# Graph phase: four rotating x_hi/x_lo split buffers with the feature splits moved a unit ahead on the scalar and gpsimd engines; deeper lag in the expert pipeline

A Trainium2 kernel in raw Bass, reviewed for correctness before it was run.

## The reference

~~~python
import numpy as np
import jax
import jax.numpy as jnp
def _softmax(x, axis=-1):
    return jax.nn.softmax(x, axis=axis)
def _gelu(x):
    return jax.nn.gelu(x, approximate=True)
def _silu(x):
    return jax.nn.silu(x)
def _sigmoid(x):
    return jax.nn.sigmoid(x)
def _layernorm(x, axis=-1, eps=1e-05):
    m = jnp.mean(x, axis=axis, keepdims=True)
    v = jnp.var(x, axis=axis, keepdims=True)
    return (x - m) / jnp.sqrt(v + eps)
def _scatter_add(tgt, idx, src, axis=0):
    return tgt.at[idx].add(src)
def _segment_sum(src, seg, n):
    return jax.ops.segment_sum(src, seg, n)
kernel_name = 'mk_adj_ffn_d1_adj_r2_8a59fe'
def setup_inputs(seed: int=0):
    np.random.seed(seed)
    _w = jnp.asarray
    def _rec_inputs():
        import jax
        import jax.numpy as jnp
        _gk = jax.random.key(seed)
        x = 7.22e-05 + 1 * jax.random.normal(jax.random.fold_in(_gk, 1), (8, 2048, 128), jnp.float32)
        _w = (1.0 + jnp.arange(2048, dtype=jnp.float32)) ** (-0.5)
        _w = _w / _w.mean()
        _pij = jnp.clip(0.00390625 * _w[:, None] * _w[None, :], 0.0, 1.0)
        _a = jax.random.uniform(jax.random.fold_in(_gk, 2), (2048, 2048)) < _pij
        _a = jnp.logical_or(_a, jnp.swapaxes(_a, -1, -2))
        _a = jnp.logical_or(_a, jnp.eye(2048, dtype=bool))
        _af = _a.astype(jnp.float32)
        _af = _af * jax.random.uniform(jax.random.fold_in(_gk, 3), (2048, 2048), jnp.float32, 0.05, 0.119748)
        adj = _af
        return (x, adj)
    x, adj = _rec_inputs()
    def _L0_gnn_setup():
        import jax, jax.numpy as jnp
        import numpy as np
        B, N, F_IN, F_OUT = (8, 2048, 128, 128)
        key = jax.random.key(seed)
        k1, k2, k3 = jax.random.split(key, 3)
        H = jax.random.normal(k1, (B, N, F_IN), dtype=jnp.float32)
        W = jax.random.normal(k2, (F_IN, F_OUT), dtype=jnp.float32) * (1.0 / np.sqrt(F_IN))
        A = jax.random.normal(k3, (N, N), dtype=jnp.float32) * (1.414 * np.sqrt(2.0 / (N + N)))
        return {'H': H, 'W': W, 'A': A}
    _L0_gnn_all = _L0_gnn_setup()
    _L0_gnn_in = {k: v for k, v in _L0_gnn_all.items() if k in ('W',)}
    del _L0_gnn_all
    def _L0_ffn_setup():
        import jax, jax.numpy as jnp
        import numpy as np
        NUM_EXPERTS = 8
        TOP_K = 2
        B, S, D = (8, 4096, 128)
        def _moe(tokens, router_w, w1, b1, w2, b2):
            N = tokens.shape[0]
            E = router_w.shape[0]
            logits = tokens.astype(jnp.float32) @ router_w.astype(jnp.float32).T
            probs = jax.nn.softmax(logits, axis=-1)
            rw, re = jax.lax.top_k(probs, TOP_K)
            if TOP_K > 1:
                rw = rw / jnp.maximum(rw.sum(-1, keepdims=True), 1e-12)
            rw = rw.astype(tokens.dtype)
            combine = jnp.zeros((N, E), tokens.dtype).at[jnp.arange(N)[:, None], re].set(rw)
            out = tokens
            for e in range(E):
                h = jax.nn.gelu(tokens @ w1[e] + b1[e], approximate=False)
                y = h @ w2[e] + b2[e]
                out = out + combine[:, e:e + 1] * y
            return out
        key = jax.random.key(seed)
        ks = jax.random.split(key, 4)
        scale = 1.0 / np.sqrt(D).astype(np.float32)
        return {'input_embeddings': jax.random.normal(ks[0], (B, S, D), jnp.float32), 'router_w': jax.random.normal(ks[1], (NUM_EXPERTS, D), jnp.float32) * scale, 'w1': jax.random.normal(ks[2], (NUM_EXPERTS, D, D), jnp.float32) * scale, 'b1': jnp.zeros((NUM_EXPERTS, D), jnp.float32), 'w2': jax.random.normal(ks[3], (NUM_EXPERTS, D, D), jnp.float32) * scale, 'b2': jnp.zeros((NUM_EXPERTS, D), jnp.float32)}
    _L0_ffn_all = _L0_ffn_setup()
    _L0_ffn_in = {k: v for k, v in _L0_ffn_all.items() if k in ('router_w', 'w1', 'b1', 'w2', 'b2')}
    del _L0_ffn_all
    return {'x': x, 'adj': adj, 'L0_gnn_W': _L0_gnn_in['W'], 'L0_ffn_router_w': _L0_ffn_in['router_w'], 'L0_ffn_w1': _L0_ffn_in['w1'], 'L0_ffn_b1': _L0_ffn_in['b1'], 'L0_ffn_w2': _L0_ffn_in['w2'], 'L0_ffn_b2': _L0_ffn_in['b2']}
def reference(x, adj, L0_gnn_W, L0_ffn_router_w, L0_ffn_w1, L0_ffn_b1, L0_ffn_w2, L0_ffn_b2):
    import jax
    import jax.numpy as jnp
    def _L0_gnn_ref(H, W, A):
        import jax, jax.numpy as jnp
        import numpy as np
        B, N, F_IN, F_OUT = (8, 2048, 128, 128)
        HW = jnp.einsum('bnf,fo->bno', H, W)
        A_norm = jax.nn.relu((A + A.T) * 0.5)
        D = jnp.sum(A_norm, axis=1)
        D_safe = jnp.where(D > 0, D, 1.0)
        d_inv_sqrt = jnp.where(D > 0, D_safe ** (-0.5), 0.0)
        DAD = d_inv_sqrt[:, None] * A_norm * d_inv_sqrt[None, :]
        L_norm = jnp.eye(N, dtype=H.dtype) - DAD
        out = jnp.einsum('nm,bmo->bno', L_norm, HW)
        return jax.nn.relu(out)
    def _L0_ffn_ref(input_embeddings, router_w, w1, b1, w2, b2):
        import jax, jax.numpy as jnp
        import numpy as np
        NUM_EXPERTS = 8
        TOP_K = 2
        B, S, D = (8, 4096, 128)
        def _moe(tokens, router_w, w1, b1, w2, b2):
            N = tokens.shape[0]
            E = router_w.shape[0]
            logits = tokens.astype(jnp.float32) @ router_w.astype(jnp.float32).T
            probs = jax.nn.softmax(logits, axis=-1)
            rw, re = jax.lax.top_k(probs, TOP_K)
            if TOP_K > 1:
                rw = rw / jnp.maximum(rw.sum(-1, keepdims=True), 1e-12)
            rw = rw.astype(tokens.dtype)
            combine = jnp.zeros((N, E), tokens.dtype).at[jnp.arange(N)[:, None], re].set(rw)
            out = tokens
            for e in range(E):
                h = jax.nn.gelu(tokens @ w1[e] + b1[e], approximate=False)
                y = h @ w2[e] + b2[e]
                out = out + combine[:, e:e + 1] * y
            return out
        b, s, d = input_embeddings.shape
        tokens = input_embeddings.reshape(b * s, d)
        return _moe(tokens, router_w, w1, b1, w2, b2).reshape(b, s, d)
    x = x + _L0_gnn_ref(_layernorm(x, axis=-1), L0_gnn_W, adj)
    x = x + _L0_ffn_ref(_layernorm(x, axis=-1), L0_ffn_router_w, L0_ffn_w1, L0_ffn_b1, L0_ffn_w2, L0_ffn_b2)
    return x
_drawn_inputs = setup_inputs
def setup_inputs(seed=0):
    import zlib
    import numpy as np
    out = dict(_drawn_inputs(seed))
    spreads = {'L0_ffn_b1': (0.0, 0.354), 'L0_ffn_b2': (0.0, 0.1)}
    factors = {}
    for name, (base, spread) in spreads.items():
        noise = np.random.default_rng([zlib.crc32(name.encode()), seed]).standard_normal(out[name].shape)
        drawn = base * np.exp(spread * noise) if base else spread * noise
        out[name] = jnp.asarray(drawn.astype(out[name].dtype))
    for name, factor in factors.items():
        out[name] = (out[name] * factor).astype(out[name].dtype)
    return out
~~~

## The kernel before

This version passed the check below.

Parts that the change does not touch are left out, as marked.

~~~python
import concourse.bass as bass
from concourse import mybir
from contextlib import ExitStack
FP32 = mybir.dt.float32
FP32R = mybir.dt.float32r
U32 = mybir.dt.uint32
ALU = mybir.AluOpType
ACT = mybir.ActivationFunctionType
AX = mybir.AxisListType
P = 128
class Plan:
    pass
def gnn_moe_kernel(nc, x, adj, gnn_w, router_w, w1, b1, w2, b2, out):
    B, N, D = x.shape
    E = router_w.shape[0]
    MB = N // P
    CW = 512
    NC = N // CW
    Q = CW // P
    U = NC * B
    PAIRS = B // 2
    v = Plan()
# ... lines 23 to 26 left out
    v.s_dram = nc.dram_tensor("s_scratch", (NC, P, MB, CW), FP32, kind="Internal").ap()
    v.xn_dram = nc.dram_tensor("xn_scratch", (B, P, MB, D), FP32, kind="Internal").ap()
    v.z_dram = nc.dram_tensor("z_scratch", (U, P, 2, CW), FP32, kind="Internal").ap()
    v.c_dram = nc.dram_tensor("c_scratch", (U, 2 * E, CW), FP32, kind="Internal").ap()
    v.res_dram = nc.dram_tensor("res_scratch", (U, P, CW), FP32, kind="Internal").ap()
    ctx = ExitStack()
    with ctx:
# ... lines 34 to 42 left out
            c[0] += size
            return t
        def sem(name):
            return ctx.enter_context(nc.semaphore(name))
        v.banks = [ctx.enter_context(nc.psum_tensor(f"bank{i}", [P, 512], FP32)) for i in range(8)]
        v.ident = sb("ident", [P, P], FP32)
        v.ones = sb("ones", [P, P], FP32)
        v.neg_half = sb("neg_half", [P, MB], FP32)
        v.iota_e = sb("iota_e", [P, Q, E], FP32)
        v.gnn_w_sb = sb("gnn_w_sb", [P, P], FP32)
        v.rwt_sb = sb("rwt_sb", [P, E], FP32)
        v.b1_sb = sb("b1_sb", [P, E], FP32)
        v.d_row = sb("d_row", [P, N], FP32)
        v.d_col = sb("d_col", [P, 2 * MB], FP32)
        base = cursor[0]
        at = [base]
        v.low = [sb(f"low{i}", [P, N], FP32, at) for i in range(3)]
        v.up = [sb(f"up{i}", [P, MB - 1, P], FP32, at) for i in range(3)]
        v.total = [sb(f"total{i}", [P, CW], FP32, at) for i in range(4)]
        v.s_low = [sb(f"s_low{i}", [P, N], FP32, at) for i in range(2)]
        v.s_up = [sb(f"s_up{i}", [P, MB - 1, P], FP32, at) for i in range(2)]
        v.deg_low = sb("deg_low", [P, MB, NC], FP32, at)
        v.deg_up = sb("deg_up", [P, MB, MB], FP32, at)
        v.deg_parts = sb("deg_parts", [P, 2, MB], FP32, at)
        v.deg = sb("deg", [P, MB], FP32, at)
        v.deg_pos = sb("deg_pos", [P, MB], FP32, at)
        v.deg_safe = sb("deg_safe", [P, MB], FP32, at)
        v.deg_root = sb("deg_root", [P, MB], FP32, at)
        v.d_inv = sb("d_inv", [P, MB], FP32, at)
        v.diag_d = sb("diag_d", [P, Q, P], FP32, at)
        v.x_in = [sb(f"x_in{i}", [P, MB, P], FP32, at) for i in range(2)]
        v.xn_out = [sb(f"xn_out{i}", [P, MB, P], FP32, at) for i in range(2)]
        v.stats0 = sb("stats0", [P, MB, 6], FP32, at)
        v.mv0 = [sb(f"mv0{i}", [P, MB, 2], FP32, at) for i in range(2)]
        v.var_eps0 = sb("var_eps0", [P, MB], FP32, at)
        v.rstd0 = sb("rstd0", [P, MB], FP32, at)
        assert at[0] <= limit, at
        at = [base]
        v.l_hi = [sb(f"l_hi{i}", [P, MB, CW], FP32R, at) for i in range(2)]
        v.l_lo = [sb(f"l_lo{i}", [P, MB, CW], FP32R, at) for i in range(2)]
        v.s_st = sb("s_st", [P, Q, CW], FP32, at)
        v.xn_in = [sb(f"xn_in{i}", [P, MB // 2, P], FP32, at) for i in range(2)]
        v.x_hi = [sb(f"x_hi{i}", [P, MB // 2, P], FP32R, at) for i in range(2)]
        v.x_lo = [sb(f"x_lo{i}", [P, MB // 2, P], FP32R, at) for i in range(2)]
        v.x_res = sb("x_res", [P, Q, P], FP32, at)
        v.y_t = sb("y_t", [P, CW], FP32, at)
        v.x1 = sb("x1", [P, Q, P], FP32, at)
        v.z = sb("z", [P, Q, P], FP32, at)
        v.res = sb("res", [P, Q, P], FP32, at)
        v.z_t = sb("z_t", [P, CW], FP32, at)
        v.z_hl = sb("z_hl", [P, 2, CW], FP32R, at)
        v.stats = sb("stats", [P, Q, 6], FP32, at)
        v.mv = sb("mv", [P, Q, 2], FP32, at)
        v.var_eps = sb("var_eps", [P, Q], FP32, at)
        v.rstd = sb("rstd", [P, Q], FP32, at)
        v.logits = sb("logits", [P, Q, E], FP32, at)
        v.top_val = sb("top_val", [P, Q, 8], FP32, at)
        v.top_idx = sb("top_idx", [P, Q, 8], U32, at)
        v.top_idx_f = sb("top_idx_f", [P, Q, 2], FP32, at)
        v.shifted = sb("shifted", [P, Q, E], FP32, at)
        v.expo = sb("expo", [P, Q, E], FP32, at)
        v.is_1st = sb("is_1st", [P, Q, E], FP32, at)
        v.is_2nd = sb("is_2nd", [P, Q, E], FP32, at)
        v.is_top = sb("is_top", [P, Q, E], FP32, at)
        v.picked = sb("picked", [P, Q, E], FP32, at)
        v.sum_all = sb("sum_all", [P, Q], FP32, at)
        v.sum_top = sb("sum_top", [P, Q], FP32, at)
        v.guarded = sb("guarded", [P, Q], FP32, at)
        v.inv_top = sb("inv_top", [P, Q], FP32, at)
        v.gate = sb("gate", [P, Q, E], FP32, at)
        v.gate_hl = sb("gate_hl", [P, Q, 2 * E], FP32, at)
        v.gate_t = sb("gate_t", [2 * E, CW], FP32, at)
        assert at[0] <= limit, at
        at = [base]
        v.w_raw = sb("w_raw", [P, 2, E, P], FP32, at)
        v.b2_raw = sb("b2_raw", [P, P], FP32, at)
        v.pick_raw = sb("pick_raw", [P, E, P], FP32, at)
        v.w1_hi = sb("w1_hi", [P, E, P], FP32R, at)
        v.w1_lo = sb("w1_lo", [P, E, P], FP32R, at)
        v.w2_hi = sb("w2_hi", [P, E, P], FP32R, at)
        v.w2_lo = sb("w2_lo", [P, E, P], FP32R, at)
        v.b2_hi = sb("b2_hi", [P, P], FP32R, at)
        v.b2_lo = sb("b2_lo", [P, P], FP32R, at)
        v.pick = sb("pick", [P, E, P], FP32R, at)
        v.z_e = [sb(f"z_e{i}", [P, 2, CW], FP32R, at) for i in range(2)]
        v.c_e = [sb(f"c_e{i}", [P, CW], FP32R, at) for i in range(2)]
        v.c_zero = sb("c_zero", [P, CW], FP32, at)
        v.r_e = [sb(f"r_e{i}", [P, CW], FP32, at) for i in range(2)]
        R = v.R = 4
# ... lines 132 to 141 left out
def build_setup(nc, sem, v):
    B, N, D, E, MB, CW, NC, Q = v.B, v.N, v.D, v.E, v.MB, v.CW, v.NC, v.Q
# ... lines 144 to 174 left out
    LNB = 4
    with nc.Block() as block:
# ... lines 177 to 198 left out
        @block.gpsimd
        def _(pool):
            pool.memset(ident[:, :], 0.0).then_inc(consts_made, 1)
            pool.memset(ones[:, :], 1.0).then_inc(consts_made, 1)
            pool.memset(v.neg_half[:, :], -0.5).then_inc(consts_made, 1)
            for e in range(E):
                pool.memset(v.iota_e[:, :, e:e + 1], float(e)).then_inc(consts_made, 1)
            pool.wait_ge(consts_made, 3 + E)
            pool.affine_select(out=ident[:, :], in_=ident[:, :], compare_op=ALU.not_equal, fill=1.0,
                               base=0, pattern=[[-1, P]], channel_multiplier=1).then_inc(consts_made, 1)
            pool.wait_ge(deg_ready, 6)
            pool.tensor_tensor(out=v.deg_root[:, :], in0=v.deg_safe[:, :], in1=v.neg_half[:, :],
                               op=ALU.pow).then_inc(root_ready, 1)
            with pool.Fori(0, B) as b:
                pool.wait_ge(ln_var, b + 1)
                pool.tensor_tensor(out=v.rstd0[:, :], in0=v.var_eps0[:, :], in1=v.neg_half[:, :],
                                   op=ALU.pow).then_inc(ln_rstd, 1)
        @block.scalar
        def _(act):
# ... lines 218 to 248 left out
            for c in range(NC):
                act.wait_ge(d_spread, c + 1)
                act.activation(v.d_row[:, c * CW:(c + 1) * CW], v.banks[4 + c % 2][:, :], ACT.Copy).then_inc(d_row_ready, 1)
            for s in range(2):
                act.wait_ge(low_out[s], 16 * sum(1 + (kk % Q != Q - 1 and kk >= Q) for kk in range(s, MB, 2)))
# ... lines 254 to 278 left out
        def _(dve):
# ... lines 280 to 311 left out
            dve.wait_ge(deg_ready, 7)
            for half in range(2):
                dve.tensor_scalar(v.d_col[:, half * MB:(half + 1) * MB], v.d_inv[:, :], -0.5, None, ALU.mult).then_inc(deg_ready, 1)
            for c in range(NC):
                if c:
# ... lines 317 to 320 left out
            def normalise(h, s):
# ... lines 322 to 332 left out
                for m in range(MB):
                    last = dve.tensor_scalar(v.xn_out[s][:, m, :], v.x_in[s][:, m, :], v.mv0[0][:, m, 0:1],
                                             v.rstd0[:, m:m + 1], ALU.subtract, ALU.mult)
                last.then_inc(xn_made, 1)
            for s in range(2):
# ... lines 338 to 342 left out
def wait(eng, semaphore, n):
    if not isinstance(n, int) or n > 0:
        eng.wait_ge(semaphore, n)
def build_graph(nc, sem, v):
    B, E, MB, CW, NC, Q, U, PAIRS = v.B, v.E, v.MB, v.CW, v.NC, v.Q, v.U, v.PAIRS
    ident = v.ident
    HB = MB // 2
    acc = [v.banks[0], v.banks[1]]
    ps_w, ps_z, ps_r, ps_c = v.banks[2], v.banks[3], v.banks[4], v.banks[5]
    xn_loaded = [sem(f"xn_loaded{i}") for i in range(2)]
    x_hi_done = sem("x_hi_done")
    x_lo_done = sem("x_lo_done")
    half_used = sem("half_used")
    s_loaded = sem("s_loaded")
    l_scaled = sem("l_scaled")
# ... lines 358 to 386 left out
    ROUTE_STEPS = 8
# ... lines 388 to 391 left out
            end = PAIRS - (c == NC - 1)
            with eng.Fori(1, end) as p:
                for s in range(2):
                    body(c, p, s, 2 * p + (B * c + s), False)
        for s in range(2):
            body(NC - 1, PAIRS - 1, s, U - 2 + s, s == 1)
    with nc.Block() as block:
        @block.sync
        def _(sp):
            def load_s(c, r):
                first = (r + c) % NC * Q
                wait(sp, l_lo_done, NC * c + r)
                sp.dma_start(v.s_st[:, :, :], v.s_dram[c][:, first:first + Q, :]).then_inc(s_loaded, 16)
            def load_x(c, b, u, half):
                wait(sp, x_lo_done, 2 * u + half - 1)
                for i in range(2):
                    g = (c + 2 * half + i) % NC
                    sp.dma_start(v.xn_in[half][:, i * Q:(i + 1) * Q, :],
                                 v.xn_dram[b, :, g * Q:(g + 1) * Q, :]
                                 ).then_inc(xn_loaded[half], 16)
            load_s(0, 0)
            load_x(0, 0, 0, 0)
            load_s(0, 1)
            load_s(0, 2)
            load_x(0, 0, 0, 1)
            load_s(0, 3)
            for c, b in ((c, b) for c in range(NC) for b in range(B)):
                u = B * c + b
                if u:
                    load_x(c, b, u, 0)
                    load_x(c, b, u, 1)
                wait(sp, x1_done, u)
                sp.dma_start(v.x_res[:, :, :],
                             v.x[b, c * CW:(c + 1) * CW, :].rearrange("(q p) f -> p q f", p=P)
                             ).then_inc(x_res_in, 16)
                if b % 2 == 0 and c + 1 < NC:
                    load_s(c + 1, b // 2)
        @block.tensor
        def _(pe):
            def propagate(c, s, u, half, blocks):
                for i in blocks:
                    r = half * HB + i
                    xh, xl = v.x_hi[half][:, i, :], v.x_lo[half][:, i, :]
                    lh, ll = v.l_hi[c % 2][:, r, :], v.l_lo[c % 2][:, r, :]
                    pe.matmul(acc[s][:, :], xh, lh, start=(r == 0), stop=False)
                    pe.matmul(acc[s][:, :], xh, ll, start=False, stop=False)
                    last = pe.matmul(acc[s][:, :], xl, lh, start=False, stop=(r == MB - 1))
                if blocks[-1] == HB - 1:
                    last.then_inc(half_used, 1)
            def project(u):
                pe.wait_ge(acc_copied, u + 1)
                wait(pe, x1_done, u)
                for q in range(Q):
                    last = pe.matmul(ps_w[:, q * P:(q + 1) * P], v.y_t[:, q * P:(q + 1) * P], v.gnn_w_sb[:, :],
                                     start=True, stop=True)
                last.then_inc(w_done, 1)
            def turn_z(u):
                pe.wait_ge(z_done, u + 1)
                for q in range(Q):
                    last = pe.transpose(ps_z[:, q * P:(q + 1) * P], v.z[:, q, :], ident[:, :])
                last.then_inc(zt_done, 1)
            def route(u):
                pe.wait_ge(z_t_done, u + 1)
                wait(pe, logits_copied, u)
                for q in range(Q):
                    last = pe.matmul(ps_r[:, q * E:(q + 1) * E], v.z_t[:, q * P:(q + 1) * P], v.rwt_sb[:, :],
                                     start=True, stop=True)
                last.then_inc(logits_done, 1)
            def turn_gate(u):
                pe.wait_ge(gate_done, u + 1)
                wait(pe, gate_copied, u)
                for q in range(Q):
                    last = pe.transpose(ps_c[0:2 * E, q * P:(q + 1) * P], v.gate_hl[:, q, :], ident[:, :])
                last.then_inc(gate_turned, 1)
            def body(c, p, s, u, last):
                known = isinstance(u, int)
                if known and u == 0:
                    pe.wait_ge(l_lo_done, 1)
                elif known and s == 0 and p == 0:
                    pe.wait_ge(l_lo_done, NC * (c + 1))
                pe.wait_ge(x_lo_done, 2 * u + 1)
                wait(pe, acc_copied, u - 1)
                propagate(c, s, u, 0, range(0, Q))
                if not (known and u < 2):
                    turn_gate(u - 2)
                if not (known and u < 1):
                    project(u - 1)
                if known and u == 0:
                    pe.wait_ge(l_lo_done, 2)
                propagate(c, s, u, 0, range(Q, HB))
                pe.wait_ge(x_lo_done, 2 * u + 2)
                if known and u == 0:
                    pe.wait_ge(l_lo_done, 3)
                propagate(c, s, u, 1, range(0, Q))
                if not (known and u < 1):
                    turn_z(u - 1)
                if known and u == 0:
                    pe.wait_ge(l_lo_done, 4)
                propagate(c, s, u, 1, range(Q, HB))
                if not (known and u < 1):
                    route(u - 1)
            over_units(pe, body)
            turn_gate(U - 2)
            project(U - 1)
            turn_z(U - 1)
            route(U - 1)
            turn_gate(U - 1)
        @block.scalar
        def _(act):
            def l_high(c, r):
                act.wait_ge(l_made, NC * c + r + 1)
                if c >= 2:
                    act.wait_ge(half_used, 2 * B * (c - 1))
                act.activation(v.l_hi[c % 2][:, bass.ds(r * Q, Q), :], v.s_st[:, :, :], ACT.Copy).then_inc(l_hi_done, 1)
            def x_high(u, half, s):
                act.wait_ge(xn_loaded[half], 32 * u + 32)
                wait(act, half_used, 2 * u + half - 1)
                act.activation(v.x_hi[half][:, :, :], v.xn_in[half][:, :, :], ACT.Copy).then_inc(x_hi_done, 1)
            def copy_acc(u, s):
                act.wait_ge(half_used, 2 * u + 2)
                wait(act, w_done, u)
                act.activation(v.y_t[:, :], acc[s][:, :], ACT.Copy).then_inc(acc_copied, 1)
            def copy_z(u):
                act.wait_ge(zt_done, u + 1)
                wait(act, logits_done, u)
                wait(act, z_lo_done, u)
                act.activation(v.z_t[:, :], ps_z[:, :], ACT.Copy).then_inc(z_t_done, 1)
                wait(act, z_stored, 16 * u)
                act.wait_ge(z_t_done, u + 1)
                act.activation(v.z_hl[:, 0, :], v.z_t[:, :], ACT.Copy).then_inc(z_hi_done, 1)
            def copy_gate(u):
                act.wait_ge(gate_turned, u + 1)
                wait(act, gate_stored, 16 * u)
                act.activation(v.gate_t[:, :], ps_c[0:2 * E, :], ACT.Copy).then_inc(gate_copied, 1)
                act.wait_ge(gate_copied, u + 1)
                act.dma_start(v.c_dram[bass.ds(u, 1)].rearrange("a e n -> (a e) n"), v.gate_t[:, :]).then_inc(gate_stored, 16)
            def store_z(u):
                act.wait_ge(res_done, u + 1)
                act.dma_start(v.res_dram[bass.ds(u, 1)].rearrange("a p n -> (a p) n"),
                              v.res[:, :, :].rearrange("p q f -> p (q f)")).then_inc(res_stored, 16)
                act.wait_ge(z_hi_done, u + 1)
                act.wait_ge(z_lo_done, u + 1)
                act.dma_start(v.z_dram[bass.ds(u, 1)].rearrange("a p h n -> (a p) h n"),
                              v.z_hl[:, :, :].bitcast(FP32)).then_inc(z_stored, 16)
            def exps(u):
                act.wait_ge(shift_done, u + 1)
                act.activation(v.expo[:, :, :], v.shifted[:, :, :], ACT.Exp).then_inc(exp_done, 1)
            l_high(0, 0)
            x_high(0, 0, 0)
            l_high(0, 1)
            l_high(0, 2)
            def body(c, p, s, u, last):
                known = isinstance(u, int)
                x_high(u, 1, s)
                if known and u == 0:
                    l_high(0, 3)
                if not (known and u < 2):
                    exps(u - 2)
                if not (known and u < 2):
                    copy_gate(u - 2)
                if s == 1 and c + 1 < NC:
                    l_high(c + 1, p)
                if not (known and u < 1):
                    copy_z(u - 1)
                if not last:
                    x_high(u + 1, 0, 1 - s)
                if not (known and u < 1):
                    store_z(u - 1)
                copy_acc(u, s)
            over_units(act, body)
            exps(U - 2)
            copy_gate(U - 2)
            copy_z(U - 1)
            store_z(U - 1)
            exps(U - 1)
            copy_gate(U - 1)
            act.wait_ge(gate_stored, 16 * U)
            act.wait_ge(res_stored, 16 * U)
            act.wait_ge(z_stored, 16 * U)
        @block.gpsimd
        def _(pool):
            def l_low(c, r):
                pool.wait_ge(l_hi_done, NC * c + r + 1)
                pool.tensor_tensor(out=v.l_lo[c % 2][:, bass.ds(r * Q, Q), :], in0=v.s_st[:, :, :],
                                   in1=v.l_hi[c % 2][:, bass.ds(r * Q, Q), :].bitcast(FP32),
                                   op=ALU.subtract).then_inc(l_lo_done, 1)
            def x_low(u, half):
                pool.wait_ge(x_hi_done, 2 * u + half + 1)
                pool.tensor_tensor(out=v.x_lo[half][:, :, :], in0=v.xn_in[half][:, :, :],
                                   in1=v.x_hi[half][:, :, :].bitcast(FP32), op=ALU.subtract).then_inc(x_lo_done, 1)
            def rstds(u):
                pool.wait_ge(var_done, u + 1)
                pool.tensor_tensor(out=v.rstd[:, :], in0=v.var_eps[:, :], in1=v.neg_half[:, 0:Q],
                                   op=ALU.pow).then_inc(rstd_done, 1)
            l_low(0, 0)
            x_low(0, 0)
            l_low(0, 1)
            l_low(0, 2)
            def body(c, p, s, u, last):
                known = isinstance(u, int)
                x_low(u, 1)
                if known and u == 0:
                    l_low(0, 3)
                if not (known and u < 1):
                    rstds(u - 1)
                if s == 1 and c + 1 < NC:
                    l_low(c + 1, p)
                if not last:
                    x_low(u + 1, 0)
            over_units(pool, body)
            rstds(U - 1)
        @block.vector
        def _(dve):
            def make_l(c, r):
                dve.wait_ge(s_loaded, 16 * (NC * c + r + 1))
                diagonal = isinstance(r, int) and r == 0
                for j in range(Q):
                    last = dve.scalar_tensor_tensor(
                        out=v.s_st[:, j, :], in0=v.s_st[:, j, :], scalar=v.d_col[:, bass.ds((r + c) * Q + j, 1)],
                        in1=v.d_row[:, c * CW:(c + 1) * CW], op0=ALU.mult, op1=ALU.mult)
                if diagonal:
                    last.then_inc(l_scaled, 1)
                    dve.wait_ge(l_scaled, c + 1)
                    for j in range(Q):
                        part = v.s_st[:, j, j * P:(j + 1) * P]
                        last = dve.tensor_tensor(out=part, in0=part, in1=ident[:, :], op=ALU.add)
                last.then_inc(l_made, 1)
            def mid(u):
                dve.wait_ge(w_done, u + 1)
                dve.wait_ge(x_res_in, 16 * u + 16)
                wait(dve, res_done, u)
                dve.scalar_tensor_tensor(out=v.x1[:, :, :].rearrange("p q f -> p (q f)"), in0=ps_w[:, :], scalar=0.0,
                                         in1=v.x_res[:, :, :].rearrange("p q f -> p (q f)"),
                                         op0=ALU.max, op1=ALU.add).then_inc(x1_done, 1)
                dve.wait_ge(x1_done, u + 1)
                for q in range(Q):
                    last = dve.bn_stats(out=v.stats[:, q, :], in_=v.x1[:, q, :])
                dve.drain()
                for q in range(Q):
                    last = dve.bn_aggr(out=v.mv[:, q, :], in_=v.stats[:, q, :])
                last.then_inc(mv_done, 1)
                dve.wait_ge(mv_done, u + 1)
                dve.tensor_scalar(v.var_eps[:, :], v.mv[:, :, 1], v.EPS, None, ALU.add).then_inc(var_done, 1)
                dve.wait_ge(rstd_done, u + 1)
                wait(dve, zt_done, u)
                for q in range(Q):
                    last = dve.tensor_scalar(v.z[:, q, :], v.x1[:, q, :], v.mv[:, q, 0:1], v.rstd[:, q:q + 1],
                                             ALU.subtract, ALU.mult)
                last.then_inc(z_done, 1)
                dve.wait_ge(z_done, u + 1)
                wait(dve, res_stored, 16 * u)
                dve.tensor_tensor(out=v.res[:, :, :], in0=v.x1[:, :, :], in1=v.z[:, :, :], op=ALU.add).then_inc(res_done, 1)
            def z_low(u):
                dve.wait_ge(z_hi_done, u + 1)
                dve.tensor_tensor(out=v.z_hl[:, 1, :], in0=v.z_t[:, :], in1=v.z_hl[:, 0, :].bitcast(FP32),
                                  op=ALU.subtract).then_inc(z_lo_done, 1)
            def gates_first(u):
                dve.wait_ge(logits_done, u + 1)
# ... lines 650 to 659 left out
                dve.tensor_tensor(out=v.shifted[:, :, :], in0=logits[:, :, :], in1=v.top_val[:, :, 0:1].to_broadcast([P, Q, E]),
                                  op=ALU.subtract).then_inc(shift_done, 1)
            def gates_second(u):
                first = ROUTE_STEPS * u
# ... lines 664 to 678 left out
                dve.wait_ge(route_step, first + 5)
                dve.tensor_reduce(out=v.sum_top[:, :], in_=v.picked[:, :, :], axis=AX.X, op=ALU.add).then_inc(route_step, 1)
                dve.wait_ge(route_step, first + 6)
                dve.scalar_tensor_tensor(out=v.guarded[:, :], in0=v.sum_all[:, :], scalar=1e-12, in1=v.sum_top[:, :],
                                         op0=ALU.mult, op1=ALU.max).then_inc(route_step, 1)
                dve.wait_ge(route_step, first + 7)
                dve.reciprocal(v.inv_top[:, :], v.guarded[:, :]).then_inc(route_step, 1)
                dve.wait_ge(route_step, first + 8)
                dve.tensor_tensor(out=v.gate[:, :, :], in0=v.picked[:, :, :],
                                  in1=v.inv_top[:, :, None].to_broadcast([P, Q, E]), op=ALU.mult).then_inc(gate_step, 1)
                dve.wait_ge(gate_step, 2 * u + 1)
                wait(dve, gate_turned, u)
                dve.tensor_copy(v.gate_hl[:, :, 0:E].bitcast(FP32R), v.gate[:, :, :]).then_inc(gate_step, 1)
                dve.wait_ge(gate_step, 2 * u + 2)
                dve.tensor_tensor(out=v.gate_hl[:, :, E:2 * E].bitcast(FP32R), in0=v.gate[:, :, :],
                                  in1=v.gate_hl[:, :, 0:E], op=ALU.subtract).then_inc(gate_done, 1)
            for r in range(NC):
                make_l(0, r)
            def body(c, p, s, u, last):
                known = isinstance(u, int)
                if not (known and u < 2):
                    gates_second(u - 2)
                if not (known and u < 1):
                    mid(u - 1)
                    z_low(u - 1)
                if s == 0 and c + 1 < NC:
                    make_l(c + 1, p)
                if not (known and u < 1):
                    gates_first(u - 1)
            over_units(dve, body)
            gates_second(U - 2)
            mid(U - 1)
            z_low(U - 1)
            gates_first(U - 1)
            gates_second(U - 1)
def build_experts(nc, sem, v):
    B, E, CW, NC, Q, U, PAIRS, R = v.B, v.E, v.CW, v.NC, v.Q, v.U, v.PAIRS, v.R
    T = E * U
    ps_h = [v.banks[0], v.banks[1]]
    ps_g = [v.banks[2], v.banks[3]]
    ps_o = [v.banks[4], v.banks[5]]
    ps_t = v.banks[6]
    LAG = 2
    consts_made = sem("e_consts_made")
    weights_in = [sem(f"weights_in{i}") for i in range(2)]
    b2_in = sem("b2_in")
    w_hi_made = sem("w_hi_made")
    w_lo_made = sem("w_lo_made")
    c_cleared = sem("c_cleared")
    z_in = [sem(f"z_in{i}") for i in range(2)]
    c_in = [sem(f"c_in{i}") for i in range(2)]
    r_in = [sem(f"r_in{i}") for i in range(2)]
    h_done = sem("h_done")
    g_done = sem("g_done")
    gelu_done = sem("gelu_done")
    gated_done = sem("gated_done")
    hi_done = sem("hi_done")
    lo_done = sem("lo_done")
    o_done = sem("o_done")
    ot_copied = sem("ot_copied")
    o_turned = sem("o_turned")
    fin_done = sem("fin_done")
    stored = [sem(f"stored{i}") for i in range(2)]
    def over_units(eng, body):
        for s in range(2):
            body(0, s, s)
        with eng.Fori(1, U // 2) as h:
            for s in range(2):
                body(h, s, 2 * h + s)
    with nc.Block() as block:
        @block.sync
        def _(sp):
            sp.dma_start(v.w_raw[:, 0, :, :], v.w1.rearrange("e d h -> d e h")).then_inc(weights_in[0], 16)
            sp.dma_start(v.w_raw[:, 1, :, :], v.w2.rearrange("e h d -> h e d")).then_inc(weights_in[1], 16)
            sp.wait_ge(consts_made, 3)
            for half in range(2):
                sp.dma_start(v.b2_raw[half * E:(half + 1) * E, :], v.b2).then_inc(b2_in, 16)
            sp.wait_ge(c_cleared, 2)
            def body(h, s, u):
                if not isinstance(u, int):
                    u = sp.snap(u)
                wait(sp, h_done, E * (u - 1) if isinstance(u, int) else E * u - E)
                sp.dma_start(v.z_e[s][:, :, :].bitcast(FP32),
                             v.z_dram[bass.ds(u, 1)].rearrange("a p h n -> (a p) h n")).then_inc(z_in[s], 16)
                wait(sp, o_done, E * (u - 1) - E + 1 if isinstance(u, int) else E * u - 2 * E + 1)
                wait(sp, g_done, E * (u - 1) if isinstance(u, int) else E * u - E)
                sp.dma_start(v.c_e[s][0:2 * E, :].bitcast(FP32),
                             v.c_dram[bass.ds(u, 1)].rearrange("a e n -> (a e) n")).then_inc(c_in[s], 16)
# ... lines 767 to 770 left out
        @block.gpsimd
        def _(pool):
            pool.memset(v.pick_raw[:, :, :], 0.0).then_inc(consts_made, 1)
            pool.memset(v.c_zero[:, :], 0.0).then_inc(consts_made, 1)
            pool.memset(v.b2_raw[:, :], 0.0).then_inc(consts_made, 1)
            for half in range(2):
                pool.wait_ge(consts_made, 3 + half)
                pool.affine_select(out=v.pick_raw[:, :, :], in_=v.pick_raw[:, :, :], compare_op=ALU.not_equal,
                                   fill=1.0, base=-half * E, pattern=[[-1, E], [0, P]],
                                   channel_multiplier=1).then_inc(consts_made, 1)
            def store(h, s, u):
                pool.wait_ge(fin_done, u + 1)
                if isinstance(u, int):
                    b, n = u % B, u // B * CW
                else:
                    b, n = u & (B - 1), (u // B) * CW
                rows = v.out[bass.ds(b, 1)][:, bass.ds(n, CW), :]
                pool.dma_start(rows.rearrange("a (q p) f -> p (a q) f", p=P),
                               v.fin[s][:, :].rearrange("p (q f) -> p q f", f=P)).then_inc(stored[s], 16)
            over_units(pool, store)
            for s in range(2):
                pool.wait_ge(stored[s], 16 * (U // 2))
        @block.tensor
        def _(pe):
# ... lines 795 to 825 left out
            def body(h, s, u):
                known = isinstance(u, int)
                for e in range(E):
                    up_product(s, u, e)
                    if e >= LAG:
                        down_product(s, u, e - LAG)
                    elif not (known and u == 0):
                        down_product(1 - s, u - 1, E + e - LAG)
                    if e == 4 and not (known and u == 0):
                        turn_out(u - 1)
            over_units(pe, body)
            for e in range(E - LAG, E):
                down_product(1, U - 1, e)
            turn_out(U - 1)
        @block.scalar
        def _(act):
            for i, half in enumerate((v.w1_hi, v.w2_hi)):
                act.wait_ge(weights_in[i], 16)
                act.activation(half[:, :, :], v.w_raw[:, i, :, :], ACT.Copy).then_inc(w_hi_made, 1)
            act.wait_ge(b2_in, 32)
            act.activation(v.b2_hi[:, :], v.b2_raw[:, :], ACT.Copy).then_inc(w_hi_made, 1)
            act.wait_ge(consts_made, 5)
            act.activation(v.pick[:, :, :], v.pick_raw[:, :, :], ACT.Copy).then_inc(w_hi_made, 1)
            def gelu(u, e):
                t = E * u + e
# ... lines 851 to 854 left out
            def high(u, e):
                t = E * u + e
                act.wait_ge(gated_done, t + 1)
                wait(act, o_done, t - R + 1)
                act.activation(v.g_hi[e % R][:, :], v.gated[e % R][:, :], ACT.Copy).then_inc(hi_done, 1)
            def copy_out(u, s):
                act.wait_ge(o_done, E * u + E)
                wait(act, o_turned, u)
                act.activation(v.o_t[:, :], ps_o[s][:, :], ACT.Copy).then_inc(ot_copied, 1)
            def body(h, s, u):
                known = isinstance(u, int)
                for e in range(E):
                    gelu(u, e)
                    if e >= 1:
                        high(u, e - 1)
                    elif not (known and u == 0):
                        high(u - 1, E - 1)
                    if e == 3 and not (known and u == 0):
                        copy_out(u - 1, 1 - s)
            over_units(act, body)
# ... lines 875 to 877 left out
        def _(dve):
# ... lines 879 to 881 left out
            for i, (hi, lo) in enumerate(((v.w1_hi, v.w1_lo), (v.w2_hi, v.w2_lo))):
                dve.wait_ge(w_hi_made, i + 1)
                dve.tensor_tensor(out=lo[:, :, :], in0=v.w_raw[:, i, :, :], in1=hi[:, :, :].bitcast(FP32),
                                  op=ALU.subtract).then_inc(w_lo_made, 1)
            dve.wait_ge(w_hi_made, 3)
            dve.tensor_tensor(out=v.b2_lo[:, :], in0=v.b2_raw[:, :], in1=v.b2_hi[:, :].bitcast(FP32),
                              op=ALU.subtract).then_inc(w_lo_made, 1)
            def scale(u, e):
                t = E * u + e
# ... lines 891 to 895 left out
            def low(u, e):
                dve.wait_ge(hi_done, E * u + e + 1)
                dve.tensor_tensor(out=v.g_lo[e % R][:, :], in0=v.gated[e % R][:, :],
                                  in1=v.g_hi[e % R][:, :].bitcast(FP32), op=ALU.subtract).then_inc(lo_done, 1)
            def finish(u, s):
                dve.wait_ge(o_turned, u + 1)
# ... lines 902 to 904 left out
            def body(h, s, u):
                known = isinstance(u, int)
                for e in range(E):
                    scale(u, e)
                    if e >= 1:
                        low(u, e - 1)
                    elif not (known and u == 0):
                        low(u - 1, E - 1)
                    if e == 6 and not (known and u == 0):
                        finish(u - 1, 1 - s)
            over_units(dve, body)
            low(U - 1, E - 1)
            finish(U - 1, 1)
_INS = ["x", "adj", "L0_gnn_W", "L0_ffn_router_w", "L0_ffn_w1", "L0_ffn_b1", "L0_ffn_w2", "L0_ffn_b2"]
def kernel(**inputs):
# ... lines 920 to 924 left out
    for name in _INS:
        a = np.ascontiguousarray(inputs[name])
        arrays[f"in_{name}"] = a
        args.append(nc.dram_tensor(f"in_{name}", a.shape, mybir.dt.from_np(a.dtype), kind="ExternalInput").ap())
    args.append(nc.dram_tensor("out", inputs["x"].shape, FP32, kind="ExternalOutput").ap())
# ... lines 930 to 933 left out
~~~

## The change

The change gives the high and low halves of the normalised features one buffer per unit parity and half, so both halves of unit u+1 can be split while the tensor engine still multiplies unit u. The scalar and gpsimd bodies now issue `x_high(u + 1, ...)` and `x_low(u + 1, ...)` early in unit u, and the prologue prepares both halves of unit 0. The reuse wait on `half_used` is relaxed by one unit to match. In the expert phase `LAG` rises from 2 to 3, so each down product trails its up product by one more expert.

~~~diff
--- before.py
+++ after.py
@@ -81,10 +81,10 @@
         v.l_hi = [sb(f"l_hi{i}", [P, MB, CW], FP32R, at) for i in range(2)]
         v.l_lo = [sb(f"l_lo{i}", [P, MB, CW], FP32R, at) for i in range(2)]
         v.s_st = sb("s_st", [P, Q, CW], FP32, at)
         v.xn_in = [sb(f"xn_in{i}", [P, MB // 2, P], FP32, at) for i in range(2)]
-        v.x_hi = [sb(f"x_hi{i}", [P, MB // 2, P], FP32R, at) for i in range(2)]
-        v.x_lo = [sb(f"x_lo{i}", [P, MB // 2, P], FP32R, at) for i in range(2)]
+        v.x_hi = [sb(f"x_hi{i}", [P, MB // 2, P], FP32R, at) for i in range(4)]
+        v.x_lo = [sb(f"x_lo{i}", [P, MB // 2, P], FP32R, at) for i in range(4)]
         v.x_res = sb("x_res", [P, Q, P], FP32, at)
         v.y_t = sb("y_t", [P, CW], FP32, at)
         v.x1 = sb("x1", [P, Q, P], FP32, at)
         v.z = sb("z", [P, Q, P], FP32, at)
@@ -430,9 +430,9 @@
         def _(pe):
             def propagate(c, s, u, half, blocks):
                 for i in blocks:
                     r = half * HB + i
-                    xh, xl = v.x_hi[half][:, i, :], v.x_lo[half][:, i, :]
+                    xh, xl = v.x_hi[2 * s + half][:, i, :], v.x_lo[2 * s + half][:, i, :]
                     lh, ll = v.l_hi[c % 2][:, r, :], v.l_lo[c % 2][:, r, :]
                     pe.matmul(acc[s][:, :], xh, lh, start=(r == 0), stop=False)
                     pe.matmul(acc[s][:, :], xh, ll, start=False, stop=False)
                     last = pe.matmul(acc[s][:, :], xl, lh, start=False, stop=(r == MB - 1))
@@ -504,10 +504,10 @@
                     act.wait_ge(half_used, 2 * B * (c - 1))
                 act.activation(v.l_hi[c % 2][:, bass.ds(r * Q, Q), :], v.s_st[:, :, :], ACT.Copy).then_inc(l_hi_done, 1)
             def x_high(u, half, s):
                 act.wait_ge(xn_loaded[half], 32 * u + 32)
-                wait(act, half_used, 2 * u + half - 1)
-                act.activation(v.x_hi[half][:, :, :], v.xn_in[half][:, :, :], ACT.Copy).then_inc(x_hi_done, 1)
+                wait(act, half_used, 2 * u + half - 3)
+                act.activation(v.x_hi[2 * s + half][:, :, :], v.xn_in[half][:, :, :], ACT.Copy).then_inc(x_hi_done, 1)
             def copy_acc(u, s):
                 act.wait_ge(half_used, 2 * u + 2)
                 wait(act, w_done, u)
                 act.activation(v.y_t[:, :], acc[s][:, :], ACT.Copy).then_inc(acc_copied, 1)
@@ -538,25 +538,25 @@
                 act.activation(v.expo[:, :, :], v.shifted[:, :, :], ACT.Exp).then_inc(exp_done, 1)
             l_high(0, 0)
             x_high(0, 0, 0)
             l_high(0, 1)
+            x_high(0, 1, 0)
             l_high(0, 2)
+            l_high(0, 3)
             def body(c, p, s, u, last):
                 known = isinstance(u, int)
-                x_high(u, 1, s)
-                if known and u == 0:
-                    l_high(0, 3)
+                if not last:
+                    x_high(u + 1, 0, 1 - s)
                 if not (known and u < 2):
                     exps(u - 2)
+                if not last:
+                    x_high(u + 1, 1, 1 - s)
                 if not (known and u < 2):
                     copy_gate(u - 2)
                 if s == 1 and c + 1 < NC:
                     l_high(c + 1, p)
                 if not (known and u < 1):
                     copy_z(u - 1)
-                if not last:
-                    x_high(u + 1, 0, 1 - s)
-                if not (known and u < 1):
                     store_z(u - 1)
                 copy_acc(u, s)
             over_units(act, body)
             exps(U - 2)
@@ -574,31 +574,31 @@
                 pool.wait_ge(l_hi_done, NC * c + r + 1)
                 pool.tensor_tensor(out=v.l_lo[c % 2][:, bass.ds(r * Q, Q), :], in0=v.s_st[:, :, :],
                                    in1=v.l_hi[c % 2][:, bass.ds(r * Q, Q), :].bitcast(FP32),
                                    op=ALU.subtract).then_inc(l_lo_done, 1)
-            def x_low(u, half):
+            def x_low(u, half, s):
                 pool.wait_ge(x_hi_done, 2 * u + half + 1)
-                pool.tensor_tensor(out=v.x_lo[half][:, :, :], in0=v.xn_in[half][:, :, :],
-                                   in1=v.x_hi[half][:, :, :].bitcast(FP32), op=ALU.subtract).then_inc(x_lo_done, 1)
+                pool.tensor_tensor(out=v.x_lo[2 * s + half][:, :, :], in0=v.xn_in[half][:, :, :],
+                                   in1=v.x_hi[2 * s + half][:, :, :].bitcast(FP32), op=ALU.subtract).then_inc(x_lo_done, 1)
             def rstds(u):
                 pool.wait_ge(var_done, u + 1)
                 pool.tensor_tensor(out=v.rstd[:, :], in0=v.var_eps[:, :], in1=v.neg_half[:, 0:Q],
                                    op=ALU.pow).then_inc(rstd_done, 1)
             l_low(0, 0)
-            x_low(0, 0)
+            x_low(0, 0, 0)
             l_low(0, 1)
+            x_low(0, 1, 0)
             l_low(0, 2)
+            l_low(0, 3)
             def body(c, p, s, u, last):
-                known = isinstance(u, int)
-                x_low(u, 1)
-                if known and u == 0:
-                    l_low(0, 3)
-                if not (known and u < 1):
+                if not last:
+                    x_low(u + 1, 0, 1 - s)
+                if not (isinstance(u, int) and u < 1):
                     rstds(u - 1)
+                if not last:
+                    x_low(u + 1, 1, 1 - s)
                 if s == 1 and c + 1 < NC:
                     l_low(c + 1, p)
-                if not last:
-                    x_low(u + 1, 0)
             over_units(pool, body)
             rstds(U - 1)
         @block.vector
         def _(dve):
@@ -717,9 +717,9 @@
     ps_h = [v.banks[0], v.banks[1]]
     ps_g = [v.banks[2], v.banks[3]]
     ps_o = [v.banks[4], v.banks[5]]
     ps_t = v.banks[6]
-    LAG = 2
+    LAG = 3
     consts_made = sem("e_consts_made")
     weights_in = [sem(f"weights_in{i}") for i in range(2)]
     b2_in = sem("b2_in")
     w_hi_made = sem("w_hi_made")
~~~

## The check

The check is the build for the chip, then a run in the instruction-level simulator with its race detector on. The run must end, and the outputs must be finite and agree with the reference within bounds. The ways it can end:

A. it passes
B. a data race: two accesses to the same memory (SBUF, PSUM or DRAM) that nothing orders, a PSUM bank conflict among them
C. a semaphore race: a wait that different increments can meet, or an increment or clear that is not ordered with a wait and can change what the wait sees
D. deadlock or hang: instructions wait on each other for ever, whether the build finds the cycle, the simulator stops, or the run times out
E. NaN or inf turns up in an output or on the way
F. wrong values: finite, but they differ from the reference by more than the check allows
G. a read of memory that was never written or still holds another tile's data, or an access out of bounds
H. the build refuses the kernel: no space, an operand or instruction that the hardware rules do not allow, or a check of the builder such as low-precision accumulation
I. the chip stops the program with an error

## The review, before the run

**Buffer reuse, x_hi and x_lo.** Since B is even, u and s have the same parity, so slot `2 * s + half` was last used by unit u-2. The matmuls of (u-2, half) bring `half_used` to 2(u-2)+half+1 = 2u+half-3, which is exactly the new wait. The gpsimd read of the old x_hi precedes those matmuls, because the tensor engine waits on `x_lo_done`. The x_lo write follows through `x_hi_done`. Safe.

**xn_in.** `load_x` waits `x_lo_done` at 2u+half-1, which is the split of (u-1, half). The splits still run in order (0,0), (0,1), (1,0), and so on. Safe.

**Prologue.** The chain is l_high(0,1), l_low(0,1), load_s(0,2), load_x(half 1), x_high(0,1), x_low(0,1). Then l_low(0,2) releases load_s(0,3). No cycle.

**SBUF space.** Persistent tensors take about 10,112 bytes per partition. l_hi and l_lo take 131,072, s_st and xn_in 16,384, and x_hi and x_lo now 32,768. The 2 KiB and 4 KiB tiles other than gate_t take 16,384, and gate_t with the small ones about 3,840. The total is about 210,560. The Trainium skill's SBUF page gives about 208 KiB usable, 212,992 bytes, so it fits by roughly 2.4 KB. The value of `limit` is not shown, and a 192 KiB limit would refuse it.

**LAG = 3 with R = 4.** `high(t)` waits for down product t-4, which the tensor engine issues after up product t-1. The last down product of unit u-1 now comes at e = 2, ahead of `turn_out` at e = 4. The tail loop uses `E - LAG`. Safe.

**Engine order in the graph phase: least trusted.** The scalar body now begins with `x_high(u + 1, 0, 1 - s)`, ahead of `exps(u - 2)`. The sync queue was not changed. Per unit it issues load_x(u), then `wait(sp, x1_done, u)` for the single x_res buffer, and only then reaches load_x(u+1). So load_x(u+1) needs x1_done >= u, which means mid(u-1) has run.

- Units 0 and 1: `x_high(1, ·)` needs only x1_done >= 0. `x_high(2, ·)` needs mid(0), which the vector engine runs in body 1 with no gates_second before it. Both proceed.
- Unit 2, scalar: the first instruction is x_high(3,0), which waits `xn_loaded[0]` >= 32·3+32 = 128. Only three loads of half 0, 96 counts, have been issued.
- Unit 2, sync: load_x(3,0) lies behind `wait(sp, x1_done, 2)`, which needs mid(1).
- Unit 2, vector: body 2 runs `gates_second(0)` before `mid(1)`. gates_second builds picked, sum_all and gate from expo. Its first lines are left out, but expo is written only by `exps`, so it must wait for `exp_done` >= 1.
- `exps(0)` sits in scalar body 2, behind x_high(3,0).

The cycle is x_high(3,0) → load_x(3,0) → x1_done 2 → mid(1) → gates_second(0) → exps(0) → x_high(3,0). The tensor engine closes it a second way: `turn_gate(0)` waits `gate_done` and precedes `project(1)`, whose w_done mid(1) also needs.

The old order avoided this. x_high(u,1) needed only mid(u-2), and x_high(u+1,0) came after `copy_z(u - 1)`, which already implies mid(u-1). The two extra buffers do not help, because the missing resource is the xn_in load held behind the x_res wait in the sync queue.

The gpsimd move has the same shape: x_low(u+1,0) now precedes rstds(u-1). mid increments x1_done before it waits on rstd_done, so that order alone would not stop the run.

**Numerics and layout.** Values and indices are otherwise unchanged, and no uninitialised read appears. No unordered access was found before the stop in unit 2.

Chances: A 3%, B 2%, C 1%, D 85%, E 0.5%, F 1%, G 1%, H 6%, I 0.5%.

Forecast: D.

## The result

The version deadlocked.

~~~text
DeadlockException: Deadlock detected!
simulate(): machine quiescent with 8 timeline(s) still parked — deadlock:
  core 0 I-1487: parked on SemWait { wait: SyncWait { sync_type: semaphore, id: 143, ant_name: Some("x1_done"), wait_mode: sem_ge_imm, wait_value: Some(2), wait_reg: None }, receive_overhead_ns: 0 }
  core 0 I-1892: parked on SemWait { wait: SyncWait { sync_type: semaphore, id: 159, ant_name: Some("gate_done"), wait_mode: sem_ge_reg, wait_value: None, wait_reg: Some("PE_tmp_1875") }, receive_overhead_ns: 12 }
  core 0 I-4086: parked on SemWait { wait: SyncWait { sync_type: semaphore, id: 132, ant_name: Some("x_hi_done"), wait_mode: sem_ge_reg, wait_value: None, wait_reg: Some("Pool_tmp_4083") }, receive_overhead_ns: 35 }
  core 0 I-4088: parked on DeviceAcquire { device: Engine { engine: Pool, component: WAIT_STAGE }, role: OTHER, parts: DeviceParts { mask: 65535, mode: 0 } }
  core 0 I-4090: parked on DeviceAcquire { device: Engine { engine: Pool, component: WAIT_STAGE }, role: OTHER, parts: DeviceParts { mask: 65535, mode: 0 } }
  core 0 I-4417: parked on SemWait { wait: SyncWait { sync_type: semaphore, id: 157, ant_name: Some("exp_done"), wait_mode: sem_ge_reg, wait_value: None, wait_reg: Some("DVE_tmp_4399") }, receive_overhead_ns: 7 }
  core 0 I-4419: parked on DeviceAcquire { device: Engine { engine: DVE, component: WAIT_STAGE }, role: OTHER, parts: DeviceParts { mask: 65535, mode: 0 } }
  core 0 I-7088: parked on SemWait { wait: SyncWait { sync_type: semaphore, id: 130, ant_name: Some("xn_loaded0"), wait_mode: sem_ge_reg, wait_value: None, wait_reg: Some("Activation_tmp_3244") }, receive_overhead_ns: 4 }
  Core 0: ACT waits for SP, SP waits for DVE, DVE waits for ACT.
  The program has branches, so an instruction said to be still to come may never run.
  Core 0: ACT is stuck at I-7088 (FusedRegOps, just before kernel.py:509): xn_loaded0 (Sem130) is 96 and must be >= 128. SP I-1491 (DMACopy, kernel.py:409) would add 16, but comes 2 instructions after I-1487, where SP is stuck; 57 more instructions would add to it.
  Core 0: SP is stuck at I-1487 (DMACopy, kernel.py:424): x1_done (Sem143) is 1 and must be >= 2. DVE I-4456 (TensorScalarPtr, kernel.py:623) would add 1, but comes 18 instructions after I-4417, where DVE is stuck; 16 more instructions would add to it.
  Core 0: DVE is stuck at I-4417 (TensorReduce, kernel.py:675): exp_done (Sem157) is 0 and must be >= 1. ACT I-3256 (Activation, kernel.py:538) would add 1, but comes 3 instructions after I-7088, where ACT is stuck; 17 more instructions would add to it.
[cut]
~~~

## The repair

A later version passed the same check. Against the failing version:

~~~diff
--- before.py
+++ after.py
@@ -411,21 +411,21 @@
                                  ).then_inc(xn_loaded[half], 16)
             load_s(0, 0)
             load_x(0, 0, 0, 0)
             load_s(0, 1)
             load_s(0, 2)
             load_x(0, 0, 0, 1)
             load_s(0, 3)
             for c, b in ((c, b) for c in range(NC) for b in range(B)):
                 u = B * c + b
-                if u:
-                    load_x(c, b, u, 0)
-                    load_x(c, b, u, 1)
+                if u + 1 < U:
+                    for half in range(2):
+                        load_x((u + 1) // B, (u + 1) % B, u + 1, half)
                 wait(sp, x1_done, u)
                 sp.dma_start(v.x_res[:, :, :],
                              v.x[b, c * CW:(c + 1) * CW, :].rearrange("(q p) f -> p q f", p=P)
                              ).then_inc(x_res_in, 16)
                 if b % 2 == 0 and c + 1 < NC:
                     load_s(c + 1, b // 2)
         @block.tensor
         def _(pe):
             def propagate(c, s, u, half, blocks):
~~~

## Why

The fault is a mismatch between two instruction orders. The change moved the first split of unit u+1 to the front of the scalar body. The sync queue still issued the loads of unit u+1 only after a wait tied to unit u.

**Code order on each engine, for unit 2 (c = 0, p = 1, s = 0):**

- **Scalar.** `x_high(u + 1, 0, 1 - s)` comes first, then `exps(u - 2)`. So x_high(3, 0) stands before exps(0).
- **Sync.** In the trip u = 2, `load_x` for unit 2 comes first, then `wait(sp, x1_done, u)` with the x_res load, then `load_s`. Only the next trip has `load_x` for unit 3.
- **Vector.** `gates_second(u - 2)` comes first, then `mid(u - 1)`. So gates_second(0) stands before mid(1).

**The waits:**

- x_high(3, 0) waits on `act.wait_ge(xn_loaded[half], 32 * u + 32)`, which is 128. Each `load_x` adds 2 × 16 = 32 to its half's semaphore. Units 0, 1 and 2 give 96. The tool prints "xn_loaded0 (Sem130) is 96 and must be >= 128".
- The missing load is in sync's next trip, behind x1_done >= 2. Only mid(0) has incremented it: "x1_done (Sem143) is 1 and must be >= 2". The second increment belongs to mid(1).
- mid(1) stands behind gates_second(0), where the vector engine waits for "exp_done (Sem157) is 0 and must be >= 1".
- That increment belongs to exps(0), which stands behind x_high(3, 0). The tool puts it "3 instructions after I-7088, where ACT is stuck".

The ring closes as the tool states it: "ACT waits for SP, SP waits for DVE, DVE waits for ACT."

The other parked engines are consistent with this. The tensor engine waits on `gate_done` in `turn_gate(u - 2)`, because gates_second(0) has not finished. Gpsimd waits on `x_hi_done`, because x_high(3, 0) has not run.

Earlier units pass. Body 0 needs unit 1's loads, which ask nothing of `x1_done`. Body 1 needs unit 2's loads, which need x1_done >= 1, and vector body 1 runs mid(0) with no gates_second before it. Unit 2 is the first with `exps` and `gates_second` in the ring.

The version before did not close the ring. Its first scalar load wait in body u was for (u, 1), which needed only x1_done >= u-1. Its x_high(u+1, 0) came after `exps(u - 2)` and `copy_z(u - 1)`.

**The repair.** Every changed line is in the sync loop and belongs to one edit. In trip u, `load_x` now loads unit u+1 ahead of `wait(sp, x1_done, u)`. The loads of unit 3 are issued in trip u = 2, after trip 1's wait for x1_done >= 1. x_high(3, 0) then depends on mid(0), which stands in vector body 1, ahead of gates_second(0). In general x_high(u+1, 0) needs mid(u-2) in place of mid(u-1), and mid(u-2) does not need exps(u-2).

`if u + 1 < U` replaces `if u`: the prologue still loads unit 0, and nothing is loaded past the last unit.

This cures the fault and does not only silence the check. The reuse guard inside `load_x`, `wait(sp, x_lo_done, 2 * u + half - 1)`, is unchanged and still waits for the previous unit's split of that `xn_in` slot. The repaired version passed.

The four x_hi/x_lo buffers, the relaxed wait `2 * u + half - 3`, the gpsimd order and `LAG = 3` all stay in the passing version. None of them is the fault.

The evidence does not settle whether moving `exps(u - 2)` ahead of the splits would also have been enough (not run). It also shows nothing of the gain in speed.

## On a chip

Yes, it should hang on a chip too: each engine reaches these waits in its program order, and the three waits hold each other for ever. This rests on the code and on the Trainium skill's page "Debugging Trainium Hangs", which names an unsatisfiable set of semaphore waits as a cause; no chip run is shown.

## The review in hindsight

The review was right in letter and in cause. The deciding step was to set the scalar engine's new first instruction against the unchanged sync queue: "load_x(3,0) lies behind `wait(sp, x1_done, 2)`, which needs mid(1)." It then went on to the vector order, where `gates_second(0)` comes before `mid(1)`.

The printed ring is the one the review traced, with the same counts: 96 against 128, and x1_done >= 2. The review inferred the `exp_done` wait from the fact that `exps` alone writes `expo`, since the opening lines of gates_second are left out above. The tool confirmed that wait.

Walking units 0 and 1 first, and showing why they pass, fixed the unit where the run stops. The remark that the gpsimd order alone would not stop the run agrees with the repair, which leaves that order as it was.

The 6% on a build refusal came from the hidden `limit`. The build reached simulation with the four buffers in place.

## What to carry to other kernels

When one engine's work is moved a unit ahead, check that the queue which feeds it runs equally far ahead; extra buffers for the result do not help if the load still sits behind a wait of the old unit. For every wait moved to the front of a loop body, list what now stands behind it, and ask whether the producer of that wait needs any of it through another engine's program order. Trace the first unit at which every guarded stage is active: here the bodies of units 0 and 1 got through on the scalar and vector engines, and the ring closed at unit 2, the first to include `exps` and `gates_second`.
